# A change to a kernel

A Trainium2 kernel in raw Bass. Each change is traced through the code before it is run; then its result is given, and at the end why.

## The inputs

From the reference program:

~~~python
kernel_name = 'mk_gps_d1_gnn_r8_bf3e38'
~~~

The reference program's inputs, by name, type and shape:

~~~text
x: float32 [1250, 768]
src: int32 [21250]
dst: int32 [21250]
L0_gnn_norm_g: float32 [768]
L0_gnn_norm_b: float32 [768]
L0_gnn_W1: float32 [768, 768]
L0_gnn_a_src1: float32 [4, 192]
L0_gnn_a_dst1: float32 [4, 192]
L0_gnn_b1: float32 [768]
L0_gnn_W2: float32 [768, 192]
L0_gnn_a_src2: float32 [2, 96]
L0_gnn_a_dst2: float32 [2, 96]
L0_gnn_b2: float32 [192]
L0_gnn_Wu: float32 [960, 768]
L0_gnn_bu: float32 [768]
L0_mix_qkv_w: float32 [768, 2304]
L0_mix_qkv_b: float32 [2304]
L0_mix_proj_w: float32 [768, 768]
L0_mix_proj_b: float32 [768]
L0_mix_fc1_w: float32 [768, 3072]
L0_mix_fc1_b: float32 [3072]
L0_mix_fc2_w: float32 [3072, 768]
L0_mix_fc2_b: float32 [768]
L0_mix_ln1_w: float32 [768]
L0_mix_ln1_b: float32 [768]
L0_mix_ln2_w: float32 [768]
L0_mix_ln2_b: float32 [768]
L0_ffn_router_w: float32 [4, 768]
L0_ffn_router_b: float32 [4]
L0_ffn_w1: float32 [4, 768, 1536]
L0_ffn_b1: float32 [4, 1536]
L0_ffn_w2: float32 [4, 1536, 768]
L0_ffn_b2: float32 [4, 768]
L0_ffn_ln_g: float32 [768]
L0_ffn_ln_b: float32 [768]
~~~

## The kernel

This version passes the check below. Parts that the changes do not touch are left out, as marked.

~~~python
from contextlib import ExitStack
import concourse.bass as bass
from concourse import mybir
N = 1250
D = 768
TP = 125
NT = N // TP
NP = NT // 2
CH = 418
NCH = 3
NF = CH * NCH
P = 128
KT = D // P
E = 21250
EPAIR = 2 * TP
NEP = E // EPAIR
H1, C1 = 4, 192
H2, C2 = 2, 96
# ... lines 19 to 34 left out
ds = bass.ds
class Chain:
    def __init__(self, eng, sem):
        self.eng, self.sem, self.n, self.links = eng, sem, 0, 0
# ... lines 39 to 51 left out
    _c += _k
NV = _c
NV1 = sum(k for _, k in VROWS)
# ... lines 55 to 61 stand in the diff
WSTAGES = [("W1", KT), ("W2", 2), ("WuT", KT), ("WuB", KT), ("KV", 2 * KT), ("Q", KT), ("PROJ", KT),
           ("MLP", MLP_GROUPS * 2 * KT), ("EXP", TOPK * EXP_GROUPS * 2 * KT)]
WBASE = {}
_n = 0
for _name, _k in WSTAGES:
    WBASE[_name] = _n // 2
    _n += _k
WTOTAL = _n
def gps_layer(nc, A, out):
    ctx = ExitStack()
    with ctx:
        sems = {}
        shared = {}
        def share(kind, tags, counts):
            for name, per_tag in counts.items():
                before = 0
# ... lines 78 to 84 stand in the diff
                                          for k in ("up", "dn", "lo") for s in range(2)})
        share("ln", ("lna", "lnb", "lnl", "lnx", "lnf"), {"st": (NT,) * 5, "ag": (NT,) * 5, "ve": (1, 2, 1, 1, 1),
                                                          "sd": (1,) * 5, "rs": (1, 2, 1, 1, 1)})
        share("gat", ("g1", "g2"), {"S": (2, 2), "S_tr": (2, 2), "srow": (2, 2), "r_out": (32, 32), "ssb": (16 * H1, 0),
# ... lines 89 to 95 left out
        def follow(kind, *parts):
            before = 0
            for name, k in parts:
                shared[name] = (kind, before)
                before += k
        follow("pe_once", ("v_tr", 1), ("e_tr", 1), ("e_bb", 1), ("e_row", 1), ("r_log", 1), ("r_gb", 1))
# ... lines 102 to 108 stand in the diff
            follow(f"act_tile{s}", (f"c_sb{s}", NP), (f"f_n{s}", NP))
            follow(f"tile_out{s}", (f"madd_out{s}", 16 * NP), (f"f_out{s}", 16 * NP))
            follow(f"dve_half{s}", (f"g_hi{s}", NP), (f"g1_a{s}", NP * H1), (f"g2_a{s}", NP * H2), (f"u_hi{s}", NP),
                   (f"m_hi{s}", NP), (f"l_hi{s}", NP), (f"ml_hi{s}", 3 * MLP_GROUPS), (f"x_hi{s}", NP),
                   (f"e0_hi{s}", 3 * EXP_GROUPS), (f"e1_hi{s}", 3 * EXP_GROUPS), (f"f_m{s}", NP))
        def sem(name):
            name = shared.get(name, (name, 0))[0]
            if name not in sems:
                sems[name] = ctx.enter_context(nc.semaphore(name))
            return sems[name]
        def at(name, value):
            name, before = shared.get(name, (name, 0))
            return sem(name), value + (before + 1 if name in LOOPED else before)
        def sb(name, shape, dt, stack=ctx):
            return stack.enter_context(nc.sbuf_tensor(name, shape, dt))
        def dram(name, shape, dt):
            return nc.dram_tensor(name, shape, dt, kind="Internal").ap()
        xn_d = dram("xn_d", (NT, TP, D), fp32)
# ... lines 127 to 132 left out
        madd_d = dram("madd_d", (NT, TP, N), bf16)
# ... lines 134 to 136 left out
        ident = sb("ident", [P, P], fp32)
# ... lines 138 to 146 left out
        rs = sb("rs", [TP, 2, NT], fp32)
        nm = sb("nm", [TP, 2, NT], fp32)
# ... lines 149 to 151 left out
        MU = sb("MU", [TP, NT, 4], fp32)
        Dc = sb("Dc", [TP, NT, 8], fp32)
        mus = sb("mus", [TP, 2, 4], fp32)
# ... lines 155 to 164 left out
        w_hi = [sb(f"w_hi{s}", [P, KT, P], f32r) for s in range(2)]
        w_lo = [sb(f"w_lo{s}", [P, KT, P], f32r) for s in range(2)]
        t0 = [sb(f"t0_{s}", [P, NF], fp32) for s in range(2)]
        Y = sb("Y", [P, KT, NF], fp32)
# ... lines 169 to 187 left out
        XA = area([("X_hi", [P, KT, NF], f32r), ("X_lo", [P, KT, NF], f32r)],
# ... lines 189 to 198 left out
        XC = area([("H_hi", [P, KT, NF], f32r), ("H_lo", [P, KT, NF], f32r)],
                  [("TOK", [TP, NT, D], fp32)] + [(f"xh{s}", [TP, D], fp32) for s in range(2)]
                  + [(f"ft{s}", [P, KT, TP], fp32) for s in range(2)]
                  + [(f"ad{s}", [TP, 2, D], fp32) for s in range(2)],
                  [("Db0", [TP, 2, N], fp32), ("Db1", [TP, 2, N], fp32), ("U0", [P, NF], fp32),
                   ("U1", [P, NF], fp32), ("R", [P, NF], fp32), ("Ph0", [TP, NF], f32r), ("Ph1", [TP, NF], f32r),
# ... lines 205 to 211 stand in the diff
                  [("e2_0", [TP, N], fp32), ("e2_1", [TP, N], fp32), ("pp0", [TP, N], fp32), ("pp1", [TP, N], fp32)],
                  [("ssb", [TP, 4, N], fp32)],
                  [("O2h", [C2, H2, NF], f32r), ("O2l", [C2, H2, NF], f32r)],
                  [("k_tok", [TP, NT, P], fp32), ("v_tok", [TP, NT, P + 2], fp32), ("kT", [P, NF], fp32), ("vT", [P, NF], fp32)],
                  [("m1", [P, NF], fp32), ("m2", [P, NF], fp32), ("m3", [P, NF], fp32)])
        acc = [ctx.enter_context(nc.psum_tensor(f"acc{s}", [P, NCH, 512], fp32)) for s in range(2)]
        aux = ctx.enter_context(nc.psum_tensor("aux", [P, 2, 512], fp32))
        X_hi, X_lo, H_hi, H_lo = XA["X_hi"], XA["X_lo"], XC["H_hi"], XC["H_lo"]
        TOK = XC["TOK"]
        def accf(s, parts=P):
            return acc[s][0:parts, :, 0:CH]
        def f3(ap):
            return ap.rearrange("p (c n) -> p c n", c=NCH)
        def vcol(name, k, parts=P):
            if isinstance(k, int):
                return V[0:parts, VC[name] + k:VC[name] + k + 1]
            return V[0:parts, ds(k + VC[name], 1)]
        block = ctx.enter_context(nc.Block())
        @block.sync
        def _(sp):
# ... lines 232 to 239 left out
            sp.dma_start(t0[0][0:2, 2 * P:2 * P + C2], A["gnn_b2"].rearrange("(r p) -> r p", p=C2)).then_inc(sem("v_in"), 16)
            for v, name in enumerate(("src", "dst")):
                sp.dma_start(XA["ei"][:, v, :], A[name].rearrange("(r e) -> r e", e=EPAIR)).then_inc(sem("e_in"), 16)
            for i in range(NT):
                sp.dma_start(TOK[:, i, :], x_t[i]).then_inc(sem("x_in"), 16)
            sp.dma_start(rb[:], A["ffn_router_b"].rearrange("(a n) -> a n", a=1)).then_inc(sem("rb_in"), 16)
            sp.wait_ge(*at("ln0_xn", NT))
            sp.dma_start(xn_d.rearrange("i t d -> t i d"), TOK[:]).then_inc(sem("xn_out"), 16)
            with sp.Fori(0, NP) as i:
                for s in range(2):
                    sp.wait_ge(*at(f"c_madd{s}", i + 1))
                    sp.dma_start(madd_d[ds(2 * i + s, 1)].rearrange("a t n -> (a t) n"),
                                 XA[f"madds{s}"][:, 0:N]).then_inc(sem(f"madd_out{s}"), 16)
# ... lines 253 to 256 left out
            def wload(stage, k, s, src):
                if not (isinstance(k, int) and k == 0):
                    sp.wait_ge(*at(f"w_split{s}", k))
                kp, kt, n = src.shape
# ... lines 261 to 274 stand in the diff
                else:
# ... lines 276 to 286 stand in the diff
                                 rows[:, h, :].partition_broadcast(TP)).then_inc(sem(f"g{g}_ssb"), 16)
# ... lines 288 to 300 stand in the diff
                    for s in range(2):
                        sp.wait_ge(*at(f"ct_out{s}", 16 * NP))
                def db_load(h, ps):
                    for v in range(2):
                        sp.dma_start(XC[f"Db{ps}"][:, v, :].rearrange("t (i u) -> t i u", u=TP),
                                     rows[:, 4 * v + h, :].partition_broadcast(TP)).then_inc(sem(f"g{g}_db{ps}"), 16)
# ... lines 307 to 313 left out
                def he_load(h):
                    if g == 1:
# ... lines 316 to 318 left out
                        sp.dma_start(XA[f"he_raw{h % 2}"][:, :, o:o + C], hv[:, :, h * C:(h + 1) * C]).then_inc(sem(f"g1_he{h % 2}"), 16)
                    else:
                        sp.dma_start(XA["he_raw0"][:, :, h * P:h * P + C], hv[:, :, h * C:(h + 1) * C]).then_inc(sem("g2_he0"), 16)
# ... lines 322 to 332 left out
            for s in range(2):
                wload("W2", WBASE["W2"], s, wcols(A["gnn_W2"], s * C2, C2))
            attention_loads(2, H2, C2, h2_d, A["gnn_a_dst2"], A["gnn_a_src2"])
            def reload(tag, src, after):
                for s_, v_ in after:
# ... lines 338 to 347 stand in the diff
            with sp.Fori(0, KT) as i:
                for s in range(2):
                    wload("KV", WBASE["KV"] + i, s, wcols(A["mix_qkv_w"], (i + (1 + s) * KT) * P))
            gemm_weights("Q", A["mix_qkv_w"][:, 0:D])
            gemm_weights("PROJ", A["mix_proj_w"])
            def addend_loads(tag, srcs, after):
                for s_, v_ in after:
                    sp.wait_ge(*at(s_, v_))
# ... lines 356 to 360 left out
            def xstore(tag, dst):
                for s in range(2):
                    sp.wait_ge(*at(f"{tag}_add{s}", NP))
                sp.dma_start(dst.rearrange("i t d -> t i d"), TOK[:]).then_inc(sem(f"{tag}_tok_out"), 16)
# ... lines 365 to 367 left out
            sp.dma_start(Y[:], gnn_d).then_inc(sem("gnn_back"), 16)
# ... lines 369 to 406 left out
        def _(pe):
# ... lines 408 to 415 left out
            def gemm(s, k, rhs_hi, rhs_lo, a, kt=KT, kp=P, mp=P, ready=None):
                pe.wait_ge(*at(f"w_split{s}", k + 1))
                for kk in range(kt):
                    if ready is not None:
                        pe.wait_ge(*ready(kk))
                    for n, (w, r) in enumerate(((w_hi, rhs_hi), (w_hi, rhs_lo), (w_lo, rhs_hi))):
                        for c in range(NCH):
                            last = nc.tensor.matmul(acc[a][0:mp, c, 0:CH], w[s][0:kp, kk, 0:mp],
                                                    r[0:kp, kk, c * CH:(c + 1) * CH],
                                                    start=(kk == 0 and n == 0), stop=(kk == kt - 1 and n == 2))
                last.then_inc(sem(f"w_done{s}"), 1)
# ... lines 427 to 453 left out
            with pe.Fori(0, NP) as i:
                for s in range(2):
                    t = 2 * i + s
                    pairs = pe.value_load(bnd[0:1, ds(t + NT, 1)], min_val=1, max_val=NEP)
# ... lines 458 to 473 left out
                for s in range(2):
                    pe.wait_ge(*at(f"c_sb{s}", i + 1))
                    for q, (a, b) in enumerate(((0, 4), (4, 8), (8, 10))):
                        bank = (3 * s + q) % 2
                        pe.wait_ge(*at("c_tc", 6 * i + 3 * s + q - (1 if 3 * s + q else 0)))
                        for j in range(a, b):
                            last = nc.tensor.transpose(aux[0:TP, bank, (j - a) * P:(j - a) * P + TP],
                                                       t0[s][0:TP, j * TP:(j + 1) * TP], ident[0:TP, 0:TP])
                        last.then_inc(sem("c_tr"), 1)
            def to_features(tag, frees):
                for f in frees:
# ... lines 485 to 495 stand in the diff
                    pe.wait_ge(*f)
                with pe.Fori(0, NP) as i:
# ... lines 498 to 547 left out
            for h in range(H1):
                hi, lo = XA[f"he_hi{h % 2}"], XA[f"he_lo{h % 2}"]
# ... lines 550 to 552 left out
            pe.wait_ge(*at("g1_x", KT))
            pe.wait_ge(*at("g1_u", H1))
            pe.wait_ge(*at("g1_o", 3 * H1))
            for s in range(2):
                gemm(s, WBASE["W2"], X_hi, X_lo, s, mp=C2)
            for s in range(2):
                pe.wait_ge(*at(f"w2_y{s}", 1))
# ... lines 560 to 579 stand in the diff
                    pe.wait_ge(*at(f"wut_y{s}", 3))
                    pe.wait_ge(*at(f"wub_y{s}", i))
                    gemm(s, WBASE["WuB"] + i, XD["O2h"], XD["O2l"], s, kt=H2, kp=C2)
# ... lines 583 to 687 left out
        def _(pool):
# ... lines 689 to 726 left out
            with pool.Fori(0, NP) as i:
                for s in range(2):
                    pool.wait_ge(*at(f"c_sb{s}", i + 1))
                    pool.wait_ge(*at(f"madd_out{s}", 16 * i))
                    pool.sem_inc(sem("pool_go"), 1)
                    nc.gpsimd.tensor_scalar(XA[f"madds{s}"][:, 0:N], t0[s][0:TP, 0:N], 0.0, -BIG,
                                            ALU.is_equal, ALU.mult).then_inc(sem(f"c_madd{s}"), 1)
            def wsplit(s, k, kp=P, kt=KT, n=P):
                raw, hi, lo = (w[s][0:kp, 0:kt, 0:n] for w in (w_raw, w_hi, w_lo))
                pool.wait_ge(*at(f"w_in{s}", 16 * (k + 1)))
                pool.wait_ge(*at(f"w_done{s}", k))
                pool.sem_inc(sem("pool_go"), 1)
                nc.gpsimd.tensor_copy(hi, raw).then_inc(sem(f"w_hi{s}"), 1)
                pool.wait_ge(*at(f"w_hi{s}", k + 1))
                nc.gpsimd.tensor_tensor(lo, raw, hi.bitcast(fp32), ALU.subtract).then_inc(sem(f"w_split{s}"), 1)
            def wsplits(stage, pairs=3, extra=0, **kw):
# ... lines 743 to 763 stand in the diff
                    s = t % 2
                    if keep:
                        pool.wait_ge(*at(f"{tag}_ev{s}", t // 2 + 1))
                        nc.gpsimd.tensor_copy(Y[:, :, t * TP:(t + 1) * TP], XC[f"ft{s}"][:]).then_inc(sem(f"{tag}_y{s}"), 1)
                    if t + 2 < NT:
                        xh(t + 2)
            to_features("g", 0, [("lnb_rs", 2), ("c_acc0", NP), ("c_acc1", NP), ("c_tc", 3 * NT), ("c_madd0", NP), ("c_madd1", NP),
                                 ("madd_out0", 16 * NP), ("madd_out1", 16 * NP), ("ct_out0", 16 * NP), ("ct_out1", 16 * NP)], pads=True)
            wsplits("W1")
# ... lines 773 to 778 stand in the diff
                nc.gpsimd.memset(XC["R"][:], 0.0).then_inc(sem(f"g{g}_R0"), 1)
                if g == 1:
                    nc.gpsimd.memset(XA["he_raw0"][:, :, C:2 * P], 1.0)
# ... lines 782 to 786 left out
                def split(h):
                    ps = h % 2 if g == 1 else 0
                    pool.wait_ge(*at(f"g{g}_hh", h + 1))
                    nc.gpsimd.tensor_tensor(XA[f"he_lo{ps}"][:], XA[f"he_raw{ps}"][:], XA[f"he_hi{ps}"][:].bitcast(fp32),
                                            ALU.subtract).then_inc(sem(f"g{g}_hs"), 1)
# ... lines 792 to 803 left out
            def stage_y(tag, frees):
                for s_, v_ in frees:
                    pool.wait_ge(*at(s_, v_))
                with pool.Fori(0, NP) as i:
                    for s in range(2):
                        pool.wait_ge(*at(f"{tag}_yt{s}", i))
                        nc.gpsimd.tensor_copy(XC[f"ft{s}"][:], Y[:, :, ds((2 * i + s) * TP, TP)]).then_inc(sem(f"{tag}_ys{s}"), 1)
# ... lines 811 to 819 stand in the diff
            pool.wait_ge(*at("wub_y1", 3))
            nc.gpsimd.memset(XD["v_tok"][:, :, P:P + 2], 1.0).then_inc(sem("kv_ones"), 1)
            wsplits("KV", KT)
            pool.wait_ge(*at("kv_h", 7 * KT))
            with pool.Fori(0, 3) as i:
                for s in range(2):
# ... lines 826 to 830 left out
                    nc.gpsimd.tensor_tensor(XD["kvf"][:, 1, :], KVf[:, ds(m, 1), P:P + 1].rearrange("p a n -> p (a n)").broadcast_to([P, P]),
                                            bdiag[:], ALU.mult).then_inc(sem("q_mf"), 1)
                    pool.wait_ge(*at("q_mf", m + 1))
                    pool.sem_inc(sem("pool_go"), 1)
                    nc.gpsimd.tensor_copy(XD[f"m_h{s}"][:], XD["kvf"][:]).then_inc(sem("q_mh"), 1)
                    pool.wait_ge(*at("q_mh", m + 1))
                    nc.gpsimd.tensor_tensor(XD[f"m_l{s}"][:], XD["kvf"][:], XD[f"m_h{s}"][:].bitcast(fp32), ALU.subtract).then_inc(sem("q_mat"), 1)
# ... lines 838 to 849 left out
        def _(act):
            A_ = nc.scalar.activation
# ... lines 852 to 859 left out
            A_(V[0:C2, VC["gnn_b2"]:VC["gnn_b2"] + 2], aux[0:C2, 0, 2 * P:2 * P + 2], ACT.Copy).then_inc(sem("v_cp"), 1)
            ln_root("lna", 1)
            act.wait_ge(*at("lna_rs", 1))
            with act.Fori(0, NT) as i:
                A_(TOK[:, ds(i, 1), :], TOK[:, ds(i, 1), :], ACT.Identity, scale=rs[:, 0, ds(i, 1)],
                   bias=nm[:, 0, ds(i, 1)]).then_inc(sem("ln0_xn"), 1)
            ln_root("lnb", 2)
            with act.Fori(0, NP) as i:
                for s in range(2):
                    act.wait_ge(*at(f"c_acc{s}", i + 1))
                    act.wait_ge(*at(f"c_madd{s}", i))
                    A_(f3(t0[s][0:TP, :]), accf(s, TP), ACT.Copy).then_inc(sem(f"c_sb{s}"), 1)
                for s in range(2):
                    for q, (a, b) in enumerate(((0, 4), (4, 8), (8, 10))):
# ... lines 874 to 876 left out
                        A_(XA[f"ctb{s}"][:, a:b, :],
                           aux[0:TP, (3 * s + q) % 2, 0:(b - a) * P].rearrange("p (j n) -> p j n", n=P)[:, :, 0:TP],
                           ACT.Copy).then_inc(sem("c_tc"), 1)
            def to_features(tag, g, b, frees=(), keep=False):
                for s_, v_ in frees:
                    act.wait_ge(*at(s_, v_))
                with act.Fori(0, NP) as i:
                    for s in range(2):
                        act.wait_ge(*at(f"{tag}_tr{s}", i + 1))
                        act.wait_ge(*at(f"{tag}_lo{s}", i))
# ... lines 887 to 893 stand in the diff
            with act.Fori(0, 3) as i:
                for s in range(2):
# ... lines 896 to 907 stand in the diff
                    act.wait_ge(*at(f"g{g}_he{ps}", 16 * (h // 2 + 1) if g == 1 else 32))
                    A_(XA[f"he_hi{ps}"][:], XA[f"he_raw{ps}"][:], ACT.Copy).then_inc(sem(f"g{g}_hh"), 1)
                def weights(h, i):
                    n = i + NP * h
                    for s in range(2):
                        act.wait_ge(*at(f"g{g}_a{s}", n + 1))
                        act.wait_ge(*at(f"g{g}_p{s}", n))
                        A_(t0[s][0:TP, 0:N], XD[f"e2_{s}"][:], ACT.Exp,
                           bias=S2[:, ds(2 * i + s, 1), h:h + 1].rearrange("p a b -> p (a b)")).then_inc(sem(f"g{g}_e{s}"), 1)
                    for s in range(2):
                        act.wait_ge(*at(f"g{g}_p{s}", n + 1))
                        act.wait_ge(*at(f"g{g}_pu{s}", n))
                        A_(XC[f"Ph{s}"][:, 0:N], XD[f"pp{s}"][:], ACT.Copy).then_inc(sem(f"g{g}_ph{s}"), 1)
                def sums(h):
# ... lines 922 to 925 left out
                    if g == 1:
                        A_(f3(XC["U0"][:]), accf(0), ACT.Copy)
                        A_(f3(XC["U1"][:]), accf(1), ACT.Copy).then_inc(sem("g1_u"), 1)
                    else:
                        A_(f3(XC[f"U{h}"][:]), accf(h), ACT.Copy).then_inc(sem("g2_u"), 1)
                high(0)
                for h in range(H):
# ... lines 933 to 936 left out
                    if h + 1 < H and g == 1:
                        high(h + 1)
# ... lines 939 to 944 stand in the diff
                A_(X_hi[:, m, :], Y[:, m, :], ACT.Identity, bias=vcol("gnn_b1", m)).then_inc(sem("g1_xh"), 1)
# ... lines 946 to 965 stand in the diff
                act.wait_ge(*at(done, m))
                A_(f3(t0[0][:]), accf(0), ACT.Exp, bias=vcol("mix_qkv_b", bias))
                A_(f3(t0[1][:]), accf(0), ACT.Relu, bias=vcol("mix_qkv_b", bias)).then_inc(sem(ready), 1)
# ... lines 969 to 976 left out
            def up(tag, wb, groups, func, bias):
                with act.Fori(0, groups) as g:
                    with act.Fori(0, 3) as i:
                        for s in range(2):
                            act.wait_ge(*at(f"w_done{s}", wb + 6 * g + i + 1))
# ... lines 982 to 992 left out
            for e in range(TOPK):
                er = act.value_load(rti[0:1, e:e + 1], min_val=0, max_val=EXP - 1)
                args = (f"e{e}", WBASE["EXP"] + 6 * EXP_GROUPS * e, EXP_GROUPS)
                bias = lambda m: vcol("ffn_b1", er * (2 * KT) + m)
# ... lines 997 to 1005 left out
            with act.Fori(0, NP) as i:
                for s in range(2):
                    act.wait_ge(*at(f"f_out{s}", 16 * i))
                    A_(XC[f"xh{s}"][:], TOK[:, ds(2 * i + s, 1), :].rearrange("p a n -> p (a n)"), ACT.Identity,
                       scale=rs[:, 0, ds(2 * i + s, 1)], bias=nm[:, 0, ds(2 * i + s, 1)]).then_inc(sem(f"f_n{s}"), 1)
        @block.vector
        def _(dve):
# ... lines 1013 to 1071 left out
            with dve.Fori(0, NT) as t:
                p0 = dve.value_load(bnd[0:1, ds(t, 1)], min_val=0, max_val=NEP - 1)
                pairs = dve.value_load(bnd[0:1, ds(t + NT, 1)], min_val=1, max_val=NEP)
# ... lines 1075 to 1082 left out
            def split_tiles(tag, frees=(), pool_sum=False):
                for s_, v_ in frees:
                    dve.wait_ge(*at(s_, v_))
                with dve.Fori(0, NP) as i:
# ... lines 1087 to 1093 stand in the diff
                        dve.wait_ge(*at(f"{tag}_hi{s}", i + 1))
                        v.tensor_tensor(X_lo[:, :, ds(t * TP, TP)], ft[:], X_hi[:, :, ds(t * TP, TP)].bitcast(fp32),
# ... lines 1096 to 1102 stand in the diff
                        v.tensor_copy(HT[:, a:b, ds(col, width)],
                                      aux[0:TP, (bank0 + q) % 2, 0:(b - a) * P].rearrange("p (t n) -> p t n", n=P)[:, :, 0:width]
                                      ).then_inc(sem(f"g{g}_h"), 1)
# ... lines 1106 to 1109 left out
                dve.wait_ge(*at(f"g{g}_ab", 32))
                with dve.Fori(0, NT) as i:
                    dve.wait_ge(*at(f"g{g}_s", i))
# ... lines 1113 to 1132 stand in the diff
                        dve.wait_ge(*at(f"g{g}_mx{s}", i + 1))
                        v.tensor_copy(MU[:, ds(2 * i + s, 1), 0:H].rearrange("p a h -> p (a h)"),
                                      mus[:, s, 0:H]).then_inc(sem(f"g{g}_mu{s}"), 1)
                for s in range(2):
                    dve.wait_ge(*at(f"g{g}_mu{s}", NP))
                dst, dst2 = S[:, :, 4:4 + H], S2[:, :, 4:4 + H]
                dve.wait_ge(*at(f"g{g}_S", 1))
                v.tensor_tensor(Sd[:], S[:], S2[:], ALU.subtract)
                ch.link(v.tensor_tensor(Dc[:, :, 0:H], MU[:, :, 0:H], dst, ALU.add))
# ... lines 1142 to 1144 left out
                v.tensor_tensor(Dc[:, :, 4:4 + H], dst2, MU[:, :, 0:H], ALU.subtract).then_inc(sem(f"g{g}_S"), 1)
            def head_weights(g, H):
# ... lines 1147 to 1149 left out
                def weights(h, a, b):
                    with dve.Fori(a, b) as i:
                        n = i + NP * h
                        for s in range(2):
                            dve.wait_ge(*at(f"g{g}_e{s}", n))
                            v.scalar_tensor_tensor(out=XD[f"e2_{s}"][:], in0=XC[f"Db{h % 2}"][:, 0, :],
                                                   scalar=Sd[:, ds(2 * i + s, 1), h:h + 1].rearrange("p a b -> p (a b)"),
                                                   in1=XC[f"Db{h % 2}"][:, 1, :], op0=ALU.add, op1=ALU.max).then_inc(sem(f"g{g}_a{s}"), 1)
                        for s in range(2):
# ... lines 1159 to 1161 left out
                            v.scalar_tensor_tensor(out=XD[f"pp{s}"][:], in0=t0[s][0:TP, 0:N], scalar=1.0, in1=XC[f"CT{s}"][:],
                                                   op0=ALU.min, op1=ALU.mult).then_inc(sem(f"g{g}_p{s}"), 1)
                def norm(h):
                    dve.wait_ge(*at(f"g{g}_u", h + 1))
                    if g == 1:
                        rows, U = (slice(64, 128), "U1") if h % 2 == 0 else (slice(0, 64), "U0")
# ... lines 1168 to 1170 left out
                    else:
                        rows, U = slice(96, 128), f"U{h}"
                        parts = [(slice(0, 96), f"U{h}", h)]
                    if h:
                        dve.wait_ge(*at(f"g{g}_nb", 3 * h))
                    v.reciprocal(R[rows, 0:N], XC[U][rows, 0:N]).then_inc(sem(f"g{g}_R"), 1)
                    for c in range(NCH):
# ... lines 1178 to 1184 stand in the diff
                    weights(h, 0, 2)
                    if h:
                        norm(h - 1)
# ... lines 1188 to 1205 stand in the diff
                for s in range(2):
                    dve.wait_ge(*at(f"w_done{s}", WBASE["WuB"] + i + 1))
                    dve.wait_ge(*at(f"wut_y{s}", 3))
                    v.scalar_tensor_tensor(out=yblock(2 * i + s), in0=accf(s), scalar=vcol("mix_fc2_b", 2 * i + s), in1=yblock(2 * i + s),
                                           op0=ALU.add, op1=ALU.add).then_inc(sem(f"wub_y{s}"), 1)
            split_tiles("m")
            def kT_part(m, tr):
                dve.wait_ge(*at("kv_ka", m + 1))
                if tr is not None:
                    dve.wait_ge(*at("kv_tr", tr))
                v.scalar_tensor_tensor(out=XD["kT"][:], in0=t0[0][:], scalar=1.0, in1=t0[1][:],
                                       op0=ALU.min, op1=ALU.add).then_inc(sem("kv_kT"), 1)
            def vT_part(m, tr):
                dve.wait_ge(*at("w_done1", WBASE["KV"] + 1 + m))
                if tr is not None:
                    dve.wait_ge(*at("kv_tr", tr))
                v.tensor_scalar(f3(XD["vT"][:]), accf(1), vcol("mix_qkv_b", m + 2 * KT), None, ALU.add).then_inc(sem("kv_vT"), 1)
            def tok_part(name, first):
                for q, (a, b) in enumerate(GROUPS):
                    dve.wait_ge(*at("kv_tr", first + q + 1))
                    v.tensor_copy(XD[name][:, a:b, 0:P],
                                  aux[0:TP, q % 2, 0:(b - a) * P].rearrange("p (t n) -> p t n", n=P)).then_inc(sem("kv_h"), 1)
# ... lines 1228 to 1231 left out
            dve.wait_ge(*at("kv_ones", 1))
# ... lines 1233 to 1356 left out
            with dve.Fori(0, NP) as i:
                for s in range(2):
                    xh = XC[f"xh{s}"][:]
# ... lines 1360 to 1383 left out
~~~

## The check

Each version is built for the chip and then run in the instruction-level simulator with its race detector on. The run must end, and the outputs must be finite and agree with the reference within bounds. A version can fail by a data race, a semaphore race, a deadlock, NaN or inf, wrong values, a read of memory that it has not written, or a refusal by the build. The simulator fills memory that was never written with NaN and refuses most reads of bytes that still belong to an earlier tile.

## Change 1, to the kernel above

~~~diff
--- before.py
+++ after.py
@@ -55,7 +55,7 @@
 NV2 = sum(k for _, k in VROWS2)
 BY_SLOT = """act_tile block_out c_acc c_madd ct_out dve_half f_o gat_ct gat_e gat_lo gat_mad gat_mu gat_mx gat_p
 gat_ph gat_pu mlp_dn mlp_lo mlp_up oh oh_used q_num t2_aa tf_ev tf_lo tf_tr tf_xh tile_out tt_ad tt_add
-tt_ys tt_yt w_done w_hi w_in w_split x_y""".split()
+tt_ys tt_yt u_in w_done w_hi w_in w_split x_y""".split()
 SINGLE = """c_tc c_tr e0_mish e1_mish f_x2 gat_R gat_h gat_hs gat_o gat_s gat_tr gat_u kv_h kv_kT kv_ka kv_tr kv_vT
 ln0_xn q_a q_ah q_att q_den q_hi q_lo q_mat q_mf q_mh q_mul q_rec q_s""".split()
 LOOPED = SINGLE + [name + slot for name in BY_SLOT for slot in "01"]
@@ -78,7 +78,8 @@
                 for tag, k in zip(tags, per_tag):
                     shared[f"{tag}_{name}"] = (f"{kind}_{name}", before)
                     before += k
-        share("tf", "gumlx", {f"{k}{s}": (NP,) * 5 for k in ("xh", "tr", "ev", "lo") for s in range(2)})
+        share("tf", "gumlx", {f"{k}{s}": (NP,) * 5 for k in ("tr", "ev", "lo") for s in range(2)}
+              | {f"xh{s}": (NP, 0, NP, NP, NP) for s in range(2)})
         share("tt", ("t1", "t2", "t3"), {f"{k}{s}": (NP,) * 3 for k in ("ys", "yt", "add") for s in range(2)}
               | {f"ad{s}": (16 * NP, 32 * NP, 0) for s in range(2)})
         share("mlp", ("ml", "e0", "e1"), {f"{k}{s}": (3 * MLP_GROUPS, 3 * EXP_GROUPS, 3 * EXP_GROUPS)
@@ -102,7 +103,7 @@
         follow("dve_once", ("e_f", 2), ("e_cmm", 2), ("e_ec", 1), ("e_bc", 1), ("bnd", 1), ("r_pool", 1), ("r_idx", 1),
                ("r_d", 1), ("r_gates", 1))
         follow("pool_once", ("g_pad", 1), ("u_pad", 1), ("kv_ones", 1))
-        follow("load", ("x_in", 16 * NT), ("u_tok", 16 * NT), ("m_tok", 16 * NT), ("gnn_back", 16), ("gb_in", 48))
+        follow("load", ("x_in", 16 * NT), ("m_tok", 16 * NT), ("gnn_back", 16), ("gb_in", 48))
         follow("store", ("xn_out", 16), ("gnn_out", 16), ("t1_tok_out", 16), ("t2_tok_out", 16))
         for s in range(2):
             follow(f"block_out{s}", (f"w1_y{s}", 3), (f"w2_y{s}", 1), (f"wut_y{s}", 3), (f"wub_y{s}", 3), (f"pj_y{s}", 3))
@@ -205,7 +206,10 @@
                    ("Pl0", [TP, NF], f32r), ("Pl1", [TP, NF], f32r), ("CT0", [TP, N], u16), ("CT1", [TP, N], u16)],
                   [("HT", [TP, NT, D], fp32), ("ab", [TP, 2, D], fp32),
                    ("pr", [TP, 8, C1], fp32), ("srow", [80, TP], fp32),
-                   ("mad0", [TP, N], bf16), ("mad1", [TP, N], bf16), ("trash", [TP, 4, N], bf16)])
+                   ("mad0", [TP, N], bf16), ("mad1", [TP, N], bf16), ("trash", [TP, 4, N], bf16)],
+                  [("HT2", [TP, NT, H2 * C2], fp32), ("ab2", [TP, 2, H2 * C2], fp32), ("pr2", [TP, 2 * H2, C2], fp32),
+                   ("srow2", [80, TP], fp32), ("trash2", [TP, H2, N], bf16), ("mads2", [TP, NT, N], bf16)]
+                  + [(f"uxh{s}", [TP, D], fp32) for s in range(2)] + [(f"uft{s}", [P, KT, TP], fp32) for s in range(2)])
         XD = area([("q_hi", [P, NF], f32r), ("q_lo", [P, NF], f32r), ("rden", [P, NF], fp32)]
                   + [(f"m_{b}{s}", [P, 2, P], f32r) for b in ("h", "l") for s in range(2)]
                   + [("kvf", [P, 2, P], fp32)],
@@ -261,14 +265,14 @@
                 sp.dma_start(w_raw[s][0:kp, 0:kt, 0:n], src).then_inc(sem(f"w_in{s}"), 16)
             def wcols(W, c, n=P, kp=P):
                 return W.rearrange("(k p) n -> p k n", p=kp)[:, :, ds(c, n)]
-            def gemm_weights(stage, W, n=P, kp=P, pairs=3):
-                with sp.Fori(0, pairs) as i:
+            def gemm_weights(stage, W, n=P, kp=P, pairs=(0, 3)):
+                with sp.Fori(*pairs) as i:
                     for s in range(2):
                         wload(stage, WBASE[stage] + i, s, wcols(W, (2 * i + s) * n, n, kp))
             gemm_weights("W1", A["gnn_W1"])
             def attention_loads(g, H, C, h_d, adst, asrc):
                 W = H * C
-                ab = XC["ab"]
+                HT, ab, srow = ((XC[k + ("2" if g == 2 else "")]) for k in ("HT", "ab", "srow"))
                 if g == 1:
                     for s in range(2):
                         sp.wait_ge(*at(f"g_lo{s}", NP))
@@ -276,11 +280,17 @@
                     sp.wait_ge(*at("g1_o", 3 * H1))
                 for v, a in enumerate((asrc, adst)):
                     sp.dma_start(ab[:, v, 0:W], a.rearrange("h c -> (h c)").partition_broadcast(TP)).then_inc(sem(f"g{g}_ab"), 16)
+                if g == 2:
+                    sp.dma_start(XC["mads2"][:], madd_d.rearrange("j t n -> t j n")).then_inc(sem("g2_mad0"), 16)
+                    sp.wait_ge(*at("xn_out", 16))
+                    for s in range(2):
+                        sp.dma_start(XC[f"uxh{s}"][:], xn_d[s]).then_inc(sem(f"u_in{s}"), 16)
+                    gemm_weights("WuT", A["gnn_Wu"][0:D, :], pairs=(0, 1))
                 sp.wait_ge(*at(f"g{g}_h", (3 * KT if g == 1 else 3 * H2)))
-                sp.dma_start(h_d.rearrange("i t d -> t i d"), XC["HT"][:, :, 0:W]).then_inc(sem(f"g{g}_h_out"), 16)
+                sp.dma_start(h_d.rearrange("i t d -> t i d"), HT[:, :, 0:W]).then_inc(sem(f"g{g}_h_out"), 16)
                 rows = row_d[2 * (g - 1)]
                 sp.wait_ge(*at(f"g{g}_srow", 1))
-                sp.dma_start(rows.rearrange("i c t -> (i c) t"), XC["srow"][:]).then_inc(sem(f"g{g}_r_out"), 16)
+                sp.dma_start(rows.rearrange("i c t -> (i c) t"), srow[:]).then_inc(sem(f"g{g}_r_out"), 16)
                 sp.wait_ge(*at(f"g{g}_r_out", 16))
                 for h in range(H):
                     sp.dma_start(XD["ssb"][:, h, :].rearrange("t (i u) -> t i u", u=TP),
@@ -288,13 +298,19 @@
                 if g == 1:
                     for s in range(2):
                         sp.wait_ge(*at(f"madd_out{s}", 16 * NP))
-                with sp.Fori(0, NP) as i:
-                    for s in range(2):
-                        sp.wait_ge(*at(f"g{g}_mx{s}", i))
-                        sp.dma_start(XC[f"mad{s}"][:], madd_d[ds(2 * i + s, 1)].rearrange("a t n -> (a t) n")).then_inc(sem(f"g{g}_mad{s}"), 16)
+                    with sp.Fori(0, NP) as i:
+                        for s in range(2):
+                            sp.wait_ge(*at(f"g{g}_mx{s}", i))
+                            sp.dma_start(XC[f"mad{s}"][:], madd_d[ds(2 * i + s, 1)].rearrange("a t n -> (a t) n")).then_inc(sem(f"g{g}_mad{s}"), 16)
+                else:
+                    with sp.Fori(1, NP) as i:
+                        for s in range(2):
+                            sp.wait_ge(*at(f"u_tr{s}", i))
+                            sp.dma_start(XC[f"uxh{s}"][:], xn_d[ds(2 * i + s, 1)].rearrange("a t d -> (a t) d")).then_inc(sem(f"u_in{s}"), 16)
+                    gemm_weights("WuT", A["gnn_Wu"][0:D, :], pairs=(1, 3))
                 rows = row_d[2 * (g - 1) + 1]
                 sp.wait_ge(*at(f"g{g}_srow", 2))
-                sp.dma_start(rows.rearrange("i c t -> (i c) t"), XC["srow"][:]).then_inc(sem(f"g{g}_r_out"), 16)
+                sp.dma_start(rows.rearrange("i c t -> (i c) t"), srow[:]).then_inc(sem(f"g{g}_r_out"), 16)
                 sp.wait_ge(*at(f"g{g}_r_out", 32))
                 sp.wait_ge(*at(f"g{g}_h_out", 16))
                 if g == 1:
@@ -338,10 +354,8 @@
                     sp.wait_ge(*at(s_, v_))
                 for i in range(NT):
                     sp.dma_start(TOK[:, i, :], src[i]).then_inc(sem(f"{tag}_tok"), 16)
-            reload("u", xn_d, [("g2_o", 3 * H2), ("xn_out", 16)])
-            gemm_weights("WuT", A["gnn_Wu"][0:D, :])
             gemm_weights("WuB", A["gnn_Wu"][D:D + H2 * C2, :], kp=C2)
-            reload("m", xn_d, [("u_lo0", NP), ("u_lo1", NP)])
+            reload("m", xn_d, [("g2_x", H2)])
             sp.wait_ge(*at("wub_y1", 3))
             sp.wait_ge(*at("wub_y0", 3))
             sp.dma_start(gnn_d, Y[:]).then_inc(sem("gnn_out"), 16)
@@ -485,11 +499,15 @@
                     pe.wait_ge(*f)
                 with pe.Fori(0, NP) as i:
                     for s in range(2):
-                        pe.wait_ge(*at(f"{tag}_xh{s}", i + 1))
+                        if tag == "u":
+                            pe.wait_ge(*at(f"u_in{s}", 16 * (i + 1)))
+                        else:
+                            pe.wait_ge(*at(f"{tag}_xh{s}", i + 1))
                         pe.wait_ge(*at(f"{tag}_ev{s}", i))
                         for m in range(KT):
                             last = nc.tensor.transpose(acc[s][:, m // 4, (m % 4) * P:(m % 4) * P + TP],
-                                                       XC[f"xh{s}"][:, m * P:(m + 1) * P], ident[0:TP, 0:TP])
+                                                       XC[("uxh" if tag == "u" else "xh") + str(s)][:, m * P:(m + 1) * P],
+                                                       ident[0:TP, 0:TP])
                         last.then_inc(sem(f"{tag}_tr{s}"), 1)
             def to_tokens(tag, frees):
                 for f in frees:
@@ -560,20 +578,24 @@
                 transpose_tiles(t0[s], C2, s, "g2", 3 * s, s, s)
             pe.wait_ge(*at("g2_h", 3 * H2))
             attention_rows(2, 1)
+            to_features("u", [])
+            for s in range(2):
+                pe.wait_ge(*at(f"u_ev{s}", NP))
+                pe.wait_ge(*at(f"u_lo{s}", NP))
+            def wut(a, b):
+                with pe.Fori(a, b) as i:
+                    for s in range(2):
+                        pe.wait_ge(*at(f"wut_y{s}", i))
+                        gemm(s, WBASE["WuT"] + i, X_hi, X_lo, s)
+            wut(0, 2)
             attention_rows(2, 2)
+            wut(2, 3)
             for h in range(H2):
+                pe.wait_ge(*at(f"wut_y{h}", 3))
                 hi, lo = XA["he_hi0"], XA["he_lo0"]
                 attention_head(2, h, [(h, hi[:, :, h * P:(h + 1) * P], lo[:, :, h * P:(h + 1) * P])],
                                (lambda: attention_norm(2, h - 1, 2)) if h else None)
             attention_norm(2, H2 - 1, 2)
-            to_features("u", [at("g2_u", H2)])
-            for s in range(2):
-                pe.wait_ge(*at(f"u_ev{s}", NP))
-                pe.wait_ge(*at(f"u_lo{s}", NP))
-            with pe.Fori(0, 3) as i:
-                for s in range(2):
-                    pe.wait_ge(*at(f"wut_y{s}", i))
-                    gemm(s, WBASE["WuT"] + i, X_hi, X_lo, s)
             pe.wait_ge(*at("g2_x", H2))
             with pe.Fori(0, 3) as i:
                 for s in range(2):
@@ -743,21 +765,20 @@
                 with pool.Fori(0, pairs) as i:
                     for s in range(2):
                         wsplit(s, WBASE[stage] + extra + i, **kw)
+            def x_pads(tag):
+                nc.gpsimd.memset(X_hi[:, :, N:NF].bitcast(fp32), 0.0)
+                nc.gpsimd.memset(X_lo[:, :, N:NF].bitcast(fp32), 0.0).then_inc(sem(f"{tag}_pad"), 1)
             def to_features(tag, k, frees, pads=False, keep=False):
                 for s_, v_ in frees:
                     pool.wait_ge(*at(s_, v_))
                 if pads:
-                    nc.gpsimd.memset(X_hi[:, :, N:NF].bitcast(fp32), 0.0)
-                    nc.gpsimd.memset(X_lo[:, :, N:NF].bitcast(fp32), 0.0).then_inc(sem(f"{tag}_pad"), 1)
+                    x_pads(tag)
                 def xh(t):
                     s = t % 2
                     if t >= 2:
                         pool.wait_ge(*at(f"{tag}_tr{s}", t // 2))
-                    if k is None:
-                        nc.gpsimd.tensor_copy(XC[f"xh{s}"][:], TOK[:, t, :]).then_inc(sem(f"{tag}_xh{s}"), 1)
-                    else:
-                        nc.gpsimd.tensor_scalar(XC[f"xh{s}"][:], TOK[:, t, :], rs[:, k, t:t + 1], nm[:, k, t:t + 1],
-                                                ALU.mult, ALU.add).then_inc(sem(f"{tag}_xh{s}"), 1)
+                    nc.gpsimd.tensor_scalar(XC[f"xh{s}"][:], TOK[:, t, :], rs[:, k, t:t + 1], nm[:, k, t:t + 1],
+                                            ALU.mult, ALU.add).then_inc(sem(f"{tag}_xh{s}"), 1)
                 xh(0)
                 xh(1)
                 for t in range(NT):
@@ -773,6 +794,9 @@
             def attention(g, H, C):
                 pool.wait_ge(*at(f"g{g}_r_out", 32))
                 pool.wait_ge(*at(f"g{g}_h_out", 16))
+                if g == 2:
+                    for s in range(2):
+                        pool.wait_ge(*at(f"w_done{s}", WBASE["WuT"] + 3))
                 for s in range(2):
                     for k in ("Ph", "Pl"):
                         nc.gpsimd.memset(XC[f"{k}{s}"][:, N:NF].bitcast(fp32), 0.0)
@@ -811,9 +835,11 @@
             attention(1, H1, C1)
             for s in range(2):
                 wsplit(s, WBASE["W2"], n=C2)
+            for s in range(2):
+                pool.wait_ge(*at(f"w_done{s}", WBASE["W2"] + 1))
+            x_pads("u")
+            wsplits("WuT")
             attention(2, H2, C2)
-            to_features("u", None, [("u_tok", 16 * NT), ("g2_hs", 1)], pads=True)
-            wsplits("WuT")
             wsplits("WuB", kp=C2, kt=H2)
             to_features("m", 1, [("m_tok", 16 * NT)])
             pool.wait_ge(*at("wub_y0", 3))
@@ -887,7 +913,7 @@
                         if keep:
                             act.wait_ge(*at(f"{tag}_y{s}", i))
                         for m in range(KT):
-                            last = A_(XC[f"ft{s}"][:, m, :], acc[s][:, m // 4, (m % 4) * P:(m % 4) * P + TP],
+                            last = A_(XC[("uft" if tag == "u" else "ft") + str(s)][:, m, :], acc[s][:, m // 4, (m % 4) * P:(m % 4) * P + TP],
                                       ACT.Identity, scale=vcol(g, m), bias=vcol(b, m))
                         last.then_inc(sem(f"{tag}_ev{s}"), 1)
             to_features("g", "gnn_norm_g", "gnn_norm_b")
@@ -896,12 +922,20 @@
                     act.wait_ge(*at(f"w_done{s}", WBASE["W1"] + i + 1))
                     act.wait_ge(*at("g1_h", 6 * i))
                     A_(f3(t0[s][:]), accf(s), ACT.Copy).then_inc(sem(f"w1_y{s}"), 1)
+            def attention_row(g, n):
+                act.wait_ge(*at(f"g{g}_S_tr", n))
+                if n == 2:
+                    act.wait_ge(*at(f"g{g}_r_out", 16))
+                A_(XC["srow" if g == 1 else "srow2"][:], aux[0:80, 0, 0:TP], ACT.Copy).then_inc(sem(f"g{g}_srow"), 1)
+            def blocks_out(stage, ysem, bias, frees=(), pairs=(0, 3)):
+                for s_, v_ in frees:
+                    act.wait_ge(*at(s_, v_))
+                with act.Fori(*pairs) as i:
+                    for s in range(2):
+                        act.wait_ge(*at(f"w_done{s}", WBASE[stage] + i + 1))
+                        A_(Y[:, ds(2 * i + s, 1), :].rearrange("p a (c n) -> p (a c) n", c=NCH), accf(s), ACT.Identity,
+                           bias=vcol(bias, 2 * i + s)).then_inc(sem(f"{ysem}{s}"), 1)
             def attention(g, H):
-                for n in range(2):
-                    act.wait_ge(*at(f"g{g}_S_tr", n + 1))
-                    if n:
-                        act.wait_ge(*at(f"g{g}_r_out", 16))
-                    A_(XC["srow"][:], aux[0:80, 0, 0:TP], ACT.Copy).then_inc(sem(f"g{g}_srow"), 1)
                 def high(h):
                     ps = h % 2 if g == 1 else 0
                     act.wait_ge(*at(f"g{g}_ones", 1))
@@ -939,6 +973,8 @@
                     with act.Fori(1, NP) as i:
                         weights(h, i)
                 sums(H - 1)
+            attention_row(1, 1)
+            attention_row(1, 2)
             attention(1, H1)
             act.wait_ge(*at("g1_o", 3 * H1))
             for m in range(KT):
@@ -946,20 +982,15 @@
             for s in range(2):
                 act.wait_ge(*at(f"w_done{s}", WBASE["W2"] + 1))
                 A_(f3(t0[s][0:C2, :]), accf(s, C2), ACT.Copy).then_inc(sem(f"w2_y{s}"), 1)
+            attention_row(2, 1)
+            to_features("u", "one", "zero")
+            blocks_out("WuT", "wut_y", "gnn_bu", [("g1_x", KT)], (0, 2))
+            attention_row(2, 2)
+            blocks_out("WuT", "wut_y", "gnn_bu", (), (2, 3))
             attention(2, H2)
             act.wait_ge(*at("g2_o", 3 * H2))
             for h in range(H2):
-                A_(XD["O2h"][:, h, :], Y[0:C2, h, :], ACT.Identity, bias=vcol("gnn_b2", h, C2)).then_inc(sem("g2_xh"), 1)
-            def blocks_out(stage, ysem, bias, frees=()):
-                for s_, v_ in frees:
-                    act.wait_ge(*at(s_, v_))
-                with act.Fori(0, 3) as i:
-                    for s in range(2):
-                        act.wait_ge(*at(f"w_done{s}", WBASE[stage] + i + 1))
-                        A_(Y[:, ds(2 * i + s, 1), :].rearrange("p a (c n) -> p (a c) n", c=NCH), accf(s), ACT.Identity,
-                           bias=vcol(bias, 2 * i + s)).then_inc(sem(f"{ysem}{s}"), 1)
-            to_features("u", "one", "zero")
-            blocks_out("WuT", "wut_y", "gnn_bu", [("g2_x", H2)])
+                A_(XD["O2h"][:, h, :], XC[f"U{h}"][0:C2, :], ACT.Identity, bias=vcol("gnn_b2", h, C2)).then_inc(sem("g2_xh"), 1)
             to_features("m", "mix_ln1_w", "mix_ln1_b")
             def elu_parts(m, s, done, k, ready, bias):
                 act.wait_ge(*at(f"w_done{s}", k))
@@ -1087,7 +1118,7 @@
                     for s in range(2):
                         t = 2 * i + s
                         dve.wait_ge(*at(f"{tag}_ev{s}", i + 1))
-                        ft = XC[f"ft{s}"]
+                        ft = XC[("uft" if tag == "u" else "ft") + str(s)]
                         v.tensor_copy(X_hi[:, :, ds(t * TP, TP)], ft[:]).then_inc(sem(f"{tag}_hi{s}"), 1)
                         if pool_sum:
                             v.tensor_reduce(pool_i[:, ds(t, 1), :].rearrange("p a k -> p (a k)"), ft[:], AX.X, ALU.add)
@@ -1096,7 +1127,7 @@
                                         ALU.subtract).then_inc(sem(f"{tag}_lo{s}"), 1)
             split_tiles("g", [("g_pad", 1)])
             def head_terms(g, H, C, width, blocks):
-                HT, ab = XC["HT"], XC["ab"]
+                HT, ab, pr = (XC[k + ("2" if g == 2 else "")] for k in ("HT", "ab", "pr"))
                 def group(m, col, first, bank0):
                     for q, (a, b) in enumerate(GROUPS):
                         dve.wait_ge(*at(f"g{g}_tr", first + q + 1))
@@ -1113,20 +1144,25 @@
                     for k in range(2):
                         for h in range(H):
                             last = v.scalar_tensor_tensor(
-                                out=XC["pr"][:, 4 * k + h, 0:C], in0=HT[:, ds(i, 1), h * C:(h + 1) * C].rearrange("p a n -> p (a n)"),
+                                out=pr[:, H * k + h, 0:C], in0=HT[:, ds(i, 1), h * C:(h + 1) * C].rearrange("p a n -> p (a n)"),
                                 scalar=1.0, in1=ab[:, k, h * C:(h + 1) * C], op0=ALU.mult, op1=ALU.mult,
                                 accum_out=S[:, ds(i, 1), 4 * k + h:4 * k + h + 1].rearrange("p a n -> p (a n)"))
                     last.then_inc(sem(f"g{g}_s"), 1)
                 dve.wait_ge(*at(f"g{g}_s", NT))
                 v.tensor_scalar(S2[:], S[:], NEG, None, ALU.mult).then_inc(sem(f"g{g}_S"), 1)
+            def maxima(g, H):
+                if g == 2:
+                    dve.wait_ge(*at("g2_mad0", 16))
                 dve.wait_ge(*at(f"g{g}_ssb", 16 * H))
                 with dve.Fori(0, NP) as i:
                     for s in range(2):
-                        dve.wait_ge(*at(f"g{g}_mad{s}", 16 * (i + 1)))
+                        if g == 1:
+                            dve.wait_ge(*at(f"g{g}_mad{s}", 16 * (i + 1)))
                         dve.wait_ge(*at(f"g{g}_mu{s}", i))
                         dve.sem_inc(sem("dve_go"), 1)
                         for h in range(H):
-                            last = v.tensor_tensor_reduce(out=XC["trash"][:, h, :], in0=XD["ssb"][:, h, :], in1=XC[f"mad{s}"][:],
+                            mask = XC[f"mad{s}"][:] if g == 1 else XC["mads2"][:, ds(2 * i + s, 1), :].rearrange("p a n -> p (a n)")
+                            last = v.tensor_tensor_reduce(out=XC["trash" if g == 1 else "trash2"][:, h, :], in0=XD["ssb"][:, h, :], in1=mask,
                                                           scale=1.0, scalar=-3e38, op0=ALU.add, op1=ALU.max,
                                                           accum_out=mus[:, s, h:h + 1])
                         last.then_inc(sem(f"g{g}_mx{s}"), 1)
@@ -1178,7 +1214,8 @@
                         cs = slice(c * CH, (c + 1) * CH)
                         dve.wait_ge(*at(f"g{g}_nb", 3 * h + c + 1))
                         for r, u, blk in parts:
-                            last = v.tensor_tensor(Y[r, blk, cs], XC[u][r, cs], aux[r, c % 2, 0:CH], ALU.mult)
+                            out_ = Y[r, blk, cs] if g == 1 else XC[u][r, cs]
+                            last = v.tensor_tensor(out_, XC[u][r, cs], aux[r, c % 2, 0:CH], ALU.mult)
                         last.then_inc(sem(f"g{g}_o"), 1)
                 for h in range(H):
                     dve.wait_ge(*at(f"g{g}_db{h % 2}", 32 * (h // 2 + 1)))
@@ -1188,18 +1225,20 @@
                     weights(h, 2, NP)
                 norm(H - 1)
             head_terms(1, H1, C1, P, KT)
+            maxima(1, H1)
             head_weights(1, H1)
             for m in range(KT):
                 dve.wait_ge(*at("g1_xh", m + 1))
                 v.scalar_tensor_tensor(out=X_lo[:, m, :], in0=Y[:, m, :], scalar=vcol("gnn_b1", m), in1=X_hi[:, m, :].bitcast(fp32),
                                        op0=ALU.add, op1=ALU.subtract).then_inc(sem("g1_x"), 1)
             head_terms(2, H2, C2, C2, 2)
+            split_tiles("u", [("u_pad", 1)])
+            maxima(2, H2)
             head_weights(2, H2)
             for h in range(H2):
                 dve.wait_ge(*at("g2_xh", h + 1))
-                v.scalar_tensor_tensor(out=XD["O2l"][:, h, :], in0=Y[0:C2, h, :], scalar=vcol("gnn_b2", h, C2),
+                v.scalar_tensor_tensor(out=XD["O2l"][:, h, :], in0=XC[f"U{h}"][0:C2, :], scalar=vcol("gnn_b2", h, C2),
                                        in1=XD["O2h"][:, h, :].bitcast(fp32), op0=ALU.add, op1=ALU.subtract).then_inc(sem("g2_x"), 1)
-            split_tiles("u", [("u_pad", 1)])
             def yblock(m):
                 return Y[:, ds(m, 1), :].rearrange("p a (c n) -> p (a c) n", c=NCH)
             with dve.Fori(0, 3) as i:
~~~

### Trace

1. The hunks in order.
 - `u_in` joins `BY_SLOT`. `tf_xh` gets count 0 for tag u. `u_tok` leaves `load`.
 - XC gets an overlay: `HT2, ab2, pr2, srow2, trash2, mads2, uxh0/1, uft0/1`.
 - sp: `gemm_weights` takes a range. For g == 2 one DMA loads all masks, x tiles go to `uxh`, and WuT loads are split (0,1)/(1,3). Reload "u" is gone, and reload "m" waits `g2_x`.
 - pe: u transposes and the WuT gemms move before and around `attention_rows(2, 2)`. Each head waits `wut_y{h}` 3.
 - pool: `x_pads("u")` and WuT splits come before `attention(2)`, which gains a wait on `w_done` WuT+3.
 - act: `attention_row` and `blocks_out` are separated, u features and WuT outputs move earlier, and O2h reads U.
 - dve: `pr` is indexed `H*k+h`, `maxima` is split off, `split_tiles("u")` comes before it, and the g2 norm is in place in U.

2. Counts.
 - For `xh`, tag m starts at NP = 5 and nothing increments `u_xh`, since pe waits `u_in` instead.
 - `m_tok` starts at 160 after `x_in`, which matches the removal of 160 u increments.
 - `g2_mad0` is waited at 16 above g1's count, and sp issues that DMA after `at("g1_o", 3 * H1)`, so no g1 waiter remains.
 - The `u_in{s}` waits are 16, 32, ..., 80 plus the LOOPED offset. Load i follows `u_tr{s}` ≥ i, and pe posts that only after `u_in` ≥ 16*i, so one transfer per semaphore is in flight. This keeps the Trainium skill's DMA warning about two transfers filling one count from applying.

3. Space in XC, per partition. The overlay is 7680 + 1536 + 1536 + 500 + 5000 + 25000 + 6144 + 6000 = 53396 bytes. `H_hi` + `H_lo` is 2*30096 = 60192, so the area need not grow. `pr2` has 4 rows and the highest index is 2*1+1 = 3.

4. Do the new XC buffers meet g1's? In listed order, `mads2` spans 16252-41252, over Db1's tail, U0, U1, R, Ph0 and the start of Ph1. `uxh` spans 41252-47396, over Ph1 and Pl0. sp issues both after `g1_o` 12. The last norm posts that count after the heads were summed (`g1_u`), after the R products (`g1_nb`), and after the U reads. The old readers are done. `uft` is written by act only after `u_tr`, which is downstream of the same wait.

5. Do g2's later XC writes meet the overlay? Db loads come after `g2_r_out` 32 and `g2_h_out` 16. The second row follows `maxima`, so `mads2`, `trash2` and `pr2` are finished, and `srow2` has been stored. Pool's Ph/Pl tails and R also wait WuT+3, which is past every u transpose and split. CT0 starts at 55112, above 53396. Closed.

6. Deadlock?
 - sp puts WuT pair 0 in flight, then passes `g2_h`, row 1, ssb and u tiles 1..4. pe does row 1, then u; act does row 1, then u; dve does head terms, then u. None of these needs a later sp step.
 - `wut(0, 2)`: pair 1 is loaded after pair 0 splits. Its split waits for pair 0's gemm, and pe runs that first.
 - Pair 2 is loaded after pair 1 splits. The second row needs `maxima`, whose masks and ssb are already issued.
 - Pool enters `attention(2)` after pair 2. `wut(2, 3)` needs nothing from there.
 - No cycle.

7. PSUM. u transposes fill `acc` after `w2_y`. pe waits `u_ev` NP before `wut`, then `wut_y` i per trip, and `wut_y{h}` 3 before head h. Row copies use `aux`, and the two rows are ordered by `attention_rows`, partly left out. No bank is newly shared.

8. Y and U.
 - `blocks_out` for WuT writes Y after `g1_x` 6, the last dve read of the g1 value. The g2 norm now writes `XC[u][r, cs]` from the same elements, rows 0:96, while the reciprocal reads rows 96:128. Neither output overwrites an unread source.
 - act waits `g2_o` 6, dve waits `g2_xh`, and TOK is overwritten only after `g2_x` 2. The values agree.

9. X_hi/X_lo, first use. `x_pads("u")` waits for both W2 gemms. dve writes after `u_pad` and `u_ev`. pe waits for `u_lo` 5. The first use is ordered.

10. X_hi/X_lo, last use. `wut(2, 3)` reads all of X_hi and X_lo after `attention_rows(2, 2)`. Who writes XA next? `he_raw0`, `he_hi0` and `he_lo0` are also in XA. X_hi + X_lo are 60192 bytes. One he tile, as the head slices show, is NT * 2P * 4 = 10240 bytes, and g1 uses raw, hi and lo in two slots, 61440 bytes, essentially the whole area. The exact offsets are left out. Pool's ones and `he_lo`, and act's `he_hi` behind `g2_ones`, are covered by the added `pool.wait_ge(*at(f"w_done{s}", WBASE["WuT"] + 3))`, which only makes sense if these bytes are shared with X.

11. Is the DMA into `he_raw0` covered too? It is `sp.dma_start(XA["he_raw0"][:, :, h * P:h * P + C], ...)`, in an `else` branch with no wait of its own. sp's last printed waits before it are `u_tr` up to 4, `w_split` for the WuT loads, `g2_srow` 2, `g2_r_out` 32 and `g2_h_out` 16. The last load, k = WBASE+2, waits only until the second pair is split, which follows the first pair's gemms. `g2_srow` 2 follows pe's second row, which stands before `wut(2, 3)`. None of them implies `w_done` WuT+3.

12. Could it be closed by time? Each last-pair gemm is 6*3*3 = 54 matmuls of 418 columns, two gemms in all. sp needs the row copy and one short DMA round trip of about 2 µs. The overlap is likely, and a race detector needs only the missing order. Before the change X's last reader here was the W2 gemm, finished before `g2_h`, so sp needed no further wait. The change moved a later reader in and added the wait on pool alone.

13. Could a left-out line order it? A wait on `g2_ones` in sp's unprinted lines around `he_load` would. The loaded columns h*128..h*128+96 and the ones columns look disjoint. act waits `g2_ones` and `g2_he` separately, which would be redundant if the DMA already followed the ones. No printed line supplies the order.

14. Weighing. Counts, space, XC lifetimes, PSUM and values hold. The riskiest access is the g2 `he_raw0` load over X_hi/X_lo during the third WuT pair, and no printed wait orders it. The forecast is a data race there, with the doubt resting on the unprinted sp lines and XA offsets.

Verdict before the run: it fails with a data race (chance of passing: 42 in 100).

### Result

The version deadlocked.

~~~text
DeadlockException: Deadlock detected!
simulate(): machine quiescent with 23 timeline(s) still parked — deadlock:
  core 0 I-2434: parked on SemWait { wait: SyncWait { sync_type: semaphore, id: 184, ant_name: Some("tf_ev0"), wait_mode: sem_ge_reg, wait_value: None, wait_reg: Some("PE_tmp_2431") }, receive_overhead_ns: 29 }
  core 0 I-5143: parked on SemWait { wait: SyncWait { sync_type: semaphore, id: 114, ant_name: Some("w_in0"), wait_mode: sem_ge_reg, wait_value: None, wait_reg: Some("Pool_tmp_5139") }, receive_overhead_ns: 8 }
  core 0 I-6118: parked on SemWait { wait: SyncWait { sync_type: semaphore, id: 117, ant_name: Some("tf_lo0"), wait_mode: sem_ge_reg, wait_value: None, wait_reg: Some("Activation_tmp_6115") }, receive_overhead_ns: 8 }
[cut]
~~~

## Trying a fix

PE waits on `tf_ev0`, Activation on `tf_lo0` and Pool on `w_in0`; the message is cut before any Vector entry. Each `follow` base assumes that its parts run in listed order. `dve_half{s}` still lists `u_hi{s}` after `g2_a{s}`, but the moved `split_tiles("u", [("u_pad", 1)])` now precedes `head_weights(2, H2)`. The first `u_hi0` wait wants 5 + 20 + 10 + 1 = 36 increments; only 5 + 20 + 1 = 26 exist. No `u_lo0` follows, so Activation, then PE, then sp's `u_tr` waits and WuT loads stop. The list must place `u_hi` before `g2_a`; its line serves every user. Other printed follow lists keep their order. Step 11's unordered `he_raw0` load likely races next, so sp also needs `w_done` WuT+3.

~~~diff
--- before.py
+++ after.py
@@ -110,5 +110,5 @@
             follow(f"act_tile{s}", (f"c_sb{s}", NP), (f"f_n{s}", NP))
             follow(f"tile_out{s}", (f"madd_out{s}", 16 * NP), (f"f_out{s}", 16 * NP))
-            follow(f"dve_half{s}", (f"g_hi{s}", NP), (f"g1_a{s}", NP * H1), (f"g2_a{s}", NP * H2), (f"u_hi{s}", NP),
+            follow(f"dve_half{s}", (f"g_hi{s}", NP), (f"g1_a{s}", NP * H1), (f"u_hi{s}", NP), (f"g2_a{s}", NP * H2),
                    (f"m_hi{s}", NP), (f"l_hi{s}", NP), (f"ml_hi{s}", 3 * MLP_GROUPS), (f"x_hi{s}", NP),
                    (f"e0_hi{s}", 3 * EXP_GROUPS), (f"e1_hi{s}", 3 * EXP_GROUPS), (f"f_m{s}", NP))
@@ -335,4 +335,6 @@
                         sp.dma_start(XA[f"he_raw{h % 2}"][:, :, o:o + C], hv[:, :, h * C:(h + 1) * C]).then_inc(sem(f"g1_he{h % 2}"), 16)
                     else:
+                        for s in range(2):
+                            sp.wait_ge(*at(f"w_done{s}", WBASE["WuT"] + 3))
                         sp.dma_start(XA["he_raw0"][:, :, h * P:h * P + C], hv[:, :, h * C:(h + 1) * C]).then_inc(sem("g2_he0"), 16)
                 for h in range(2):
~~~

`u_hi` now starts after 25 increments and `g2_a` after 30, in the order Vector posts them; `m_hi` keeps its base of 40. The split can post `u_lo`, freeing Activation, PE and sp. The added sp wait adds no cycle: all WuT loads are issued before it, and the maxima and the second row, behind which `wut(2, 3)` stands, are already served. The remaining risk is another hidden race in the overlays or a left-out count list. Chance of passing: 77 in 100.

The patched version read memory that it had not written, or went out of bounds.

~~~text
RuntimeError: Attempt to read data for sbuf tensor X_hi (id: 42) accessed memory that's potentially conflicting with
  - he_raw0 (line 124, 
~~~

### A second try, on top of the first

The deadlock is gone and a fault that it hid shows: a read of `X_hi` meets bytes that belong to `he_raw0`; the cut message names no reader. The first KV gemm likely is. All `NF` = 3 * 418 = 1254 columns are read, but `split_tiles("m")` writes only 10 * 125 = 1250. The last four came from tag u's memset, and tag m sets none. `x_pads("u")` formerly ran after the heads. Change 1 put it before `attention(2, H2, C2)`, whose he tiles then overwrite the shared bytes. Tag m must set both tails again after the heads. Its `m_tok` wait follows `g2_x` 2, past every he reader, so `pads=True` fits there. Vector waits for `m_pad`, and `pool_once` counts it before `kv_ones`.

~~~diff
--- before.py
+++ after.py
@@ -103,5 +103,5 @@
         follow("dve_once", ("e_f", 2), ("e_cmm", 2), ("e_ec", 1), ("e_bc", 1), ("bnd", 1), ("r_pool", 1), ("r_idx", 1),
                ("r_d", 1), ("r_gates", 1))
-        follow("pool_once", ("g_pad", 1), ("u_pad", 1), ("kv_ones", 1))
+        follow("pool_once", ("g_pad", 1), ("u_pad", 1), ("m_pad", 1), ("kv_ones", 1))
         follow("load", ("x_in", 16 * NT), ("m_tok", 16 * NT), ("gnn_back", 16), ("gb_in", 48))
         follow("store", ("xn_out", 16), ("gnn_out", 16), ("t1_tok_out", 16), ("t2_tok_out", 16))
@@ -844,5 +844,5 @@
             attention(2, H2, C2)
             wsplits("WuB", kp=C2, kt=H2)
-            to_features("m", 1, [("m_tok", 16 * NT)])
+            to_features("m", 1, [("m_tok", 16 * NT)], pads=True)
             pool.wait_ge(*at("wub_y0", 3))
             pool.wait_ge(*at("wub_y1", 3))
@@ -1250,5 +1250,5 @@
                     v.scalar_tensor_tensor(out=yblock(2 * i + s), in0=accf(s), scalar=vcol("mix_fc2_b", 2 * i + s), in1=yblock(2 * i + s),
                                            op0=ALU.add, op1=ALU.add).then_inc(sem(f"wub_y{s}"), 1)
-            split_tiles("m")
+            split_tiles("m", [("m_pad", 1)])
             def kT_part(m, tr):
                 dve.wait_ge(*at("kv_ka", m + 1))
~~~

Both tails become zero again before tag m's splits, and the KV gemms reach them through `m_lo`. Pool posts `g_pad`, `u_pad`, `m_pad`, `kv_ones` in the listed order, so Vector's new wait needs three increments and `kv_ones` four. Vector has already posted `g2_x` when it waits, so no cycle arises. What remains is a fault in later tags or an overlay that the left-out lines hide. Chance of passing: 84 in 100.

The patched version passed the check.

The first patched run no longer reported the deadlock, which bears out the `dve_half` order, since an added wait on sp cannot release Vector. The pass came with tag m's tails as the only further change, which bears them out. The patched version was not run on a chip. Both faults are cured with change 1's overlap kept. The added sp wait on `w_done` WuT+3 is not proven needed: it guesses at left-out lines, may repeat an order they give, and, if they give none, holds the `he_raw0` load until the last WuT gemms end.

## Why change 1 failed

The code sets the first rule: parts that share a counter through `follow` must be incremented in the listed order. Before the change, `head_weights(2, H2)` stood ahead of `split_tiles("u", ...)`, as the list has it. The Trainium skill's page "Debugging Trainium Hangs" names unsatisfiable waits as a cause of hangs, so a chip would hang too.

The second rule is that bytes set once for several later phases must be set again when another tile takes them between. Tag m could rely on tag u's tails only while no he tile was written between the two.

The trace in hindsight. Step 2 recounted `tf_xh`, `load`, `g2_mad0` and `u_in`, but not `dve_half`. Step 6 said of the u features, "None of these needs a later sp step", and closed with "No cycle." That close is false, because the step never evaluated the inner wait on `u_hi` in `split_tiles`: Vector waits there for `g2_a` increments that it would post only later itself. The printed list, set beside the new call order on vector, shows the fault. Step 9 took `u_lo` 5 as reachable, and step 14's claim that the counts hold is false for the same reason.

Step 10's inference that he tiles share bytes with X was right: the second run shows it for `he_raw0` and `X_hi`. Steps 11 to 14 drew a race from it, which the runs printed here neither confirm nor refute, since the deadlock came first and both later versions carry the added sp wait. Steps 9 and 10 followed the first and last use by the u features, but not the next user of the tails: `to_features("m", 1, ...)` sets none after the he tiles have been there.

To carry over. When a change moves a phase earlier on an engine, list every counter that phase waits on or increments, including waits inside one engine. Where counters share a semaphore through cumulative bases, check that the listed order is still the execution order. Check too whether bytes the phase leaves for later phases are now overwritten in between.
